# Two-layer retention decoder with a quantized gated stage and routed MLP

A Trainium2 kernel in raw Bass, and a series of changes to it. Each change is traced through the code, then its result is given.

The kernel runs two layers of chunked attention and feed-forward work over four batches, then a quantized gated stage per batch, then an MLP of eight shared chunks and one routed chunk. The sync engine loads weight chunks into `rawA` and `rawB`; ACT copies each into the high half of `WA` or `WB`, and DVE subtracts to make the low half, so that the tensor engine can multiply with both halves. ACT and DVE move PSUM results into SBUF, where ACT, DVE and Pool split them the same way, and DVE adds the outputs into the resident `X`. Each compute engine has fixed lists of steps per item, each step increments a semaphore once, and `at(item, steps, name)` turns a step into the count to wait for. `wa_lo`, `wb_lo` and `b2_added` each also receive one early increment from a memset, so a wait for chunk `gc`'s low half is written `gc + 2`.

## The inputs

The reference program's inputs, by name, type and shape:

~~~text
x: float32 [4, 512, 512]
fside_BxS2xS2_0: float32 [4, 512, 512]
ctx_1024: float32 [4, 512, 256]
L0_attn_Wq: float32 [2, 512, 512]
L0_attn_Wk: float32 [2, 512, 512]
L0_attn_Wv: float32 [2, 512, 512]
L0_attn_Wg: float32 [2, 512, 512]
L0_attn_Wo: float32 [2, 512, 512]
L0_attn_gn_gamma: float32 [2, 512]
L0_attn_gn_beta: float32 [2, 512]
L0_attn_W1: float32 [2, 512, 2048]
L0_attn_b1: float32 [2, 2048]
L0_attn_W2: float32 [2, 2048, 512]
L0_attn_b2: float32 [2, 512]
L0_attn_ln_gamma: float32 [512]
L0_attn_ln_beta: float32 [512]
L0_ffn_router_weight: float32 [8, 512]
L0_ffn_sh_gate: float32 [2048, 512]
L0_ffn_sh_up: float32 [2048, 512]
L0_ffn_sh_down: float32 [512, 2048]
L0_ffn_r_gate: float32 [256, 512]
L0_ffn_r_up: float32 [256, 512]
L0_ffn_r_down: float32 [512, 256]
~~~

## The kernel

This version passes the check below. Parts that the changes do not touch are left out, as marked.

~~~python
import concourse.bass as bass
from concourse import mybir
from contextlib import ExitStack
P = 128
BATCH, SEQ, DIM = 4, 512, 512
LAYERS, HEADS, FF = 2, 8, 2048
HEAD = DIM // HEADS
KT = DIM // P
TT = SEQ // P
CHUNKS = 4
FT = FF // CHUNKS // P
INTER, MOE = 2048, 256
GW = 256
GCH = INTER // GW
QO = 512
QI = QO // 2
EXPERTS = 8
EPS = 1e-5
QEPS = 1e-6
QMAX = 127.0
MAGIC = 1.5 * 2 ** 23
SHARED = INTER // GW
MASK_AT = [0, 512, 896, 1152]
SCOLS = 1280
GROUPS = [(0, 0, 512), (512, 1, 384), (896, 2, 384)]
I_DVE = ["stats", "aggr", "vareps", "xn"]
LN_DVE = ["stats", "aggr", "vareps", "xn", "lo0", "lo1", "lo2", "lo3"]
LN_POOL = ["rstd", "hi0", "hi1", "hi2", "hi3"]
LN_PE = ["t0", "t1", "t2", "t3"]
LN_ACT = ["x0", "x1", "x2", "x3"]
A_PE = ["v", "q", "k", "g", "vt", "s0", "s1", "s2", "s3", "s4", "s5", "y"]
A_ACT = ["v", "q", "k", "g", "s0", "s1", "s2", "s3", "s4", "s5"]
A_DVE = ["q", "k", "v", "s0", "s1", "s2", "s3", "s4", "s5", "y", "ysum", "ymean", "yc", "ysq", "yvar", "yn"]
A_POOL = ["vhi", "vlo", "s0", "s1", "s2", "s3", "s4", "s5", "ysq", "rstd"]
AT_PE = ["t", "o0", "o1", "o2", "o3"]
AT_ACT = ["t", "hi"]
AT_DVE = ["lo", "o0", "o1", "o2", "o3"]
AT_POOL = ["gate"]
F_PE = ["h0", "h1", "h2", "h3"]
F_ACT = ["h0", "h1", "h2", "h3"]
F_DVE = ["lo0", "lo1", "lo2", "lo3"]
F_POOL = ["hi0", "hi1", "hi2", "hi3"]
FT_PE = ["o0", "o1", "o2", "o3"]
FT_DVE = ["o0", "o1", "o2", "o3"]
QK = {1: KT, 2: QI // P}
Q_PE = [n + s for s in "12" for k in [QK[int(s)]] for n in
        [f"x{j}_" for j in range(k)] + [f"w{j}_" for j in range(k)] + ["row_s_", "row_r_"]
        + [f"xq{j}_" for j in range(k)] + ["scale_row_"] + [f"wq{j}_" for j in range(k)]
        + [f"o{t}_" for t in range(TT)]]
Q_ACT = [n + s for s in "12" for k in [QK[int(s)]] for n in
         ["row_s_", "xq_", "xT_", "scale_row_", "wq_", "wT_"] + ["silu_"] * (s == "1")]
Q_DVE = ["x0", "stats", "aggr", "vareps", "xn"] + [n + s for s in "12" for k in [QK[int(s)]] for n in
         [f"x{j}_" for j in range(k)] + [f"w{j}_" for j in range(k)]
         + ["xmax_", "wmax_", "winv_", "ratio_", "s_", "rs_", "diag_", "xs_", "xabs_", "xscale_", "xrecip_", "xmul_", "xq_",
            "wabs_", "wscale_", "wrecip_", "diagw_", "wmul_", "wq_"]
         + [f"o{t}_" for t in range(TT)] + (["a_"] if s == "1" else ["add_"])]
Q_POOL = ["rstd"] + [n + s for s in "12" for n in ["s_", "ws_"]]
G_PE = ["g0", "u0", "g1", "u1"]
G_ACT = ["g0", "g1"]
G_DVE = ["p0", "p1", "lo0", "lo1"]
G_POOL = ["hi0", "hi1"]
GT_PE = ["o0", "o1", "o2", "o3"]
GT_DVE = ["o0", "o1", "o2", "o3"]
R_DVE = ["weights", "logits", "top", "gap", "den", "rden", "w2", "comb"]
def at(item, steps, name):
    return item * len(steps) + (steps.index(name) + 1)
def decoder_kernel(nc, x, wa_attn, wb_attn, wa_ffn, wb_ffn, params, b2, consts, decay,
                   q_w, q_ctx, wa_mlp, wb_mlp, router, out):
    f32, f32r, bf16 = mybir.dt.float32, mybir.dt.float32r, mybir.dt.bfloat16
    ALU = mybir.AluOpType
    ACT = mybir.ActivationFunctionType
    AX = mybir.AxisListType
    with ExitStack() as ctx:
        def sb(name, shape, dt):
            return ctx.enter_context(nc.sbuf_tensor(name, shape, dt))
        def sem(name):
            return ctx.enter_context(nc.semaphore(name))
        X = sb("resid", [P, BATCH * TT, DIM], f32)
        XT = sb("xT", [P, 2, BATCH, KT, SEQ], f32r)
        WA = sb("w_in", [P, 2, 2048], f32r)
        WB = sb("w_out", [P, 2, 2048], f32r)
        rawA = sb("raw_in", [P, 2048], f32)
        rawB = sb("raw_out", [P, 2048], f32)
        OP = sb("operands", [P, 8192], f32r)
        WK = sb("work", [P, 3584], f32)
# ... lines 86 to 105 left out
        bank = [ctx.enter_context(nc.psum_tensor(f"bank{i}", [P, 512], f32)) for i in range(8)]
# ... lines 107 to 109 left out
        R = sb("router", [P, 2, KT, EXPERTS], f32r)
# ... lines 111 to 124 left out
        G = OP[:, 0:4096].rearrange("p (i s f n) -> p i s f n", i=2, s=2, f=2)
# ... lines 126 to 130 left out
        S = OP[:, 3072:3072 + 4 * SCOLS].rearrange("p (r s n) -> p r s n", r=2, s=2)
        gated = WB[:, :, 1536:2048]
        wq4 = WA[:, :, :].rearrange("p s (r k n) -> p s r k n", r=4, k=KT)
        H = OP[:, :].rearrange("p (i s f n) -> p i s f n", i=2, s=2, f=FT)
# ... lines 135 to 168 left out
        def f(ap):
            return ap.bitcast(f32)
# ... lines 171 to 177 left out
        LOADS = 16 * 5
        GITEM = (SHARED + 1) * BATCH
        ADEPTH = LAYERS * 2 * CHUNKS
        LN_LAST = LAYERS * 2 * BATCH
        NITEM = CHUNKS * BATCH
        @block.sync
        def _(sp):
            sp.dma_start(prm[:, :], params).then_inc(loaded, 16)
            sp.dma_start(ident[:, :], consts[:, 0:P]).then_inc(loaded, 16)
            sp.dma_start(causal[:, :], consts[:, P:2 * P]).then_inc(loaded, 16)
            sp.dma_start(dec[:, :, :, :, :].rearrange("p a b c d -> p (a b c d)"), decay).then_inc(loaded, 16)
            sp.dma_start(Rraw[:, :, :].rearrange("p k n -> p (k n)"), router).then_inc(loaded, 16)
            for b in range(BATCH):
                sp.dma_start(X[:, b * TT:(b + 1) * TT, :],
                             x[b * SEQ:(b + 1) * SEQ, :].rearrange("(t p) n -> p t n", p=P)).then_inc(x_in[b], 16)
            def load_w(w_a, cols_a, w_b, cols_b, j, chunk):
                sp.wait_ge(wa_lo, chunk + 1)
                sp.dma_start(rawA[:, 0:cols_a], w_a[bass.ds(j, 1), :, :].rearrange("o p n -> p (o n)")).then_inc(rawA_in, 16)
                sp.wait_ge(wb_lo, chunk + 1)
                sp.dma_start(rawB[:, 0:cols_b], w_b[bass.ds(j, 1), :, :].rearrange("o p n -> p (o n)")).then_inc(rawB_in, 16)
            with sp.Fori(0, LAYERS) as layer:
                sp.wait_ge(b2_added, layer * BATCH + 1)
                sp.dma_start(b2row[:, :], b2[bass.ds(layer, 1), :].rearrange("o n -> (o n)").partition_broadcast(P)).then_inc(b2_in, 16)
                with sp.Fori(0, CHUNKS) as c:
                    load_w(wa_attn, 2048, wb_attn, 512, layer * CHUNKS + c, layer * 2 * CHUNKS + c)
                with sp.Fori(0, CHUNKS) as c:
                    load_w(wa_ffn, 2048, wb_ffn, 2048, layer * CHUNKS + c, layer * 2 * CHUNKS + CHUNKS + c)
            sp.wait_ge(ft_dve, LAYERS * NITEM * len(FT_DVE))
            def load_quant(b):
                sp.dma_start(rawB[:, :].rearrange("p (t n) -> p t n", t=TT),
                             x[bass.ds(b * SEQ, SEQ), :].rearrange("(t p) n -> p t n", p=P)).then_inc(x0_in, 16)
                sp.dma_start(rawA[:, :], q_w[bass.ds(b, 1), :, :].rearrange("o p n -> p (o n)")).then_inc(q_in, 16)
                sp.dma_start(WK[:, 0:1024], q_ctx[bass.ds(b, 1), :, :].rearrange("o p n -> p (o n)")).then_inc(qc_in, 16)
            load_quant(0)
            with sp.Fori(1, BATCH) as b:
                sp.wait_ge(q_dve, b * len(Q_DVE))
                load_quant(b)
            sp.wait_ge(q_dve, BATCH * len(Q_DVE))
            with sp.Fori(0, SHARED + 1) as j:
                load_w(wa_mlp, 2048, wb_mlp, 1024, j, ADEPTH + j)
            for b in range(BATCH):
                sp.wait_ge(gt_dve, at(SHARED * BATCH + b, GT_DVE, "o3"))
                sp.dma_start(out[b * SEQ:(b + 1) * SEQ, :].rearrange("(t p) n -> p t n", p=P),
                             X[:, b * TT:(b + 1) * TT, :]).then_inc(out_done, 16)
            sp.wait_ge(out_done, 16 * BATCH)
        @block.tensor
        def _(pe):
            pe.wait_ge(loaded, LOADS)
            pe.wait_ge(halves, 5)
            def ln_transpose(n, free):
                pe.wait_ge(ln_dve, at(n, LN_DVE, "xn"))
                for k in range(KT):
                    if k < 2:
                        if free:
                            free(k)
                    else:
                        pe.wait_ge(ln_act, at(n, LN_ACT, f"x{k - 2}"))
                    for t in range(TT):
                        mm = pe.transpose(bank[k % 2][:, t * P:(t + 1) * P], xn[:, t, k * P:(k + 1) * P], ident[:, :])
                    mm.then_inc(ln_pe, 1)
            def xt_ready(n):
                pe.wait_ge(ln_dve, at(n, LN_DVE, "lo3"))
# ... lines 240 to 314 left out
                    split_product(pe, bank[6 + t % 2][:, :],
                                  (gated[:, 0, t * P:(t + 1) * P], gated[:, 1, t * P:(t + 1) * P]),
                                  (WB[:, 0, 0:DIM], WB[:, 1, 0:DIM]), True, True).then_inc(at_pe, 1)
            def attn_chunk(base, gc, ln0):
                chunk0 = ln0 is not None
                pe.wait_ge(wa_hi, gc + 1)
                pe.wait_ge(wa_lo, gc + 2)
                for b in range(BATCH):
                    i = base + b
                    first = chunk0 and b == 0
                    if chunk0:
                        xt_ready(ln0 + b)
                    attn_head(b, i, chunk0, ln0, first)
                    if not first:
                        attn_out_transpose(i - 1)
                    attn_rest(i, first)
                    if not first:
                        attn_out(i - 1, chunk0 and b == 1)
                    attn_values(i, first)
                    if b == 0:
                        pe.wait_ge(wb_hi, gc + 1)
                        pe.wait_ge(wb_lo, gc + 2)
            def ffn_head(b, i, chunk0, ln0, first):
                for ft in range(FT):
                    if not first:
                        pe.wait_ge(f_act, at(i - 1, F_ACT, f"h{ft}"))
                    for k in range(KT):
                        mm = split_product(pe, bank[ft][:, :], hl(w1, k, slice(ft * P, (ft + 1) * P)), hl(XT, b, k),
                                           k == 0, k == KT - 1)
                    mm.then_inc(f_pe, 1)
                if chunk0 and b + 1 < BATCH:
                    ln_transpose(ln0 + b + 1, lambda k: pe.wait_ge(f_act, at(i, F_ACT, f"h{k}")))
            def ffn_out(b, i, first):
                pe.wait_ge(f_dve, at(i, F_DVE, "lo3"))
                pe.wait_ge(f_pool, at(i, F_POOL, "hi3"))
                for t in range(TT):
                    if t >= 2:
                        pe.wait_ge(ft_dve, at(i, FT_DVE, f"o{t - 2}"))
                    elif not first:
                        pe.wait_ge(ft_dve, at(i - 1, FT_DVE, f"o{t + 2}"))
                    for k in range(FT):
                        mm = split_product(pe, bank[6 + t % 2][:, :], hl(H[:, b % 2], k, slice(t * P, (t + 1) * P)),
                                           hl(w2, k), k == 0, k == FT - 1)
                    mm.then_inc(ft_pe, 1)
            def ffn_chunk(base, gc, ln0):
                chunk0 = ln0 is not None
                pe.wait_ge(wa_hi, gc + 1)
                pe.wait_ge(wa_lo, gc + 2)
                for b in range(BATCH):
                    i = base + b
                    first = chunk0 and b == 0
                    if chunk0:
                        xt_ready(ln0 + b)
                    ffn_head(b, i, chunk0, ln0, first)
                    if not first:
                        ffn_out((b - 1) % BATCH, i - 1, chunk0 and b == 1)
                    if b == 0:
                        pe.wait_ge(wb_hi, gc + 1)
                        pe.wait_ge(wb_lo, gc + 2)
            with pe.Fori(0, LAYERS) as layer:
                base, gc, ln0 = layer * NITEM, layer * 2 * CHUNKS, layer * 2 * BATCH
                ln_transpose(ln0, None)
                attn_chunk(base, gc, ln0)
                with pe.Fori(1, CHUNKS) as c:
                    attn_chunk(base + c * BATCH, gc + c, None)
                attn_out_transpose(base + NITEM - 1)
                attn_out(base + NITEM - 1, False)
                pe.wait_ge(at_dve, at(base + NITEM - 1, AT_DVE, "o3"))
                ln_transpose(ln0 + BATCH, None)
                ffn_chunk(base, gc + CHUNKS, ln0 + BATCH)
# ... lines 385 to 387 left out
            def quant_stage(b, s):
                K = QK[s]
                W = w_rows[s]
                if s == 1:
                    pe.wait_ge(q_dve, at(b, Q_DVE, "xn"))
                else:
                    pe.wait_ge(q_dve, at(b, Q_DVE, "a_1"))
                for k in range(K):
                    if k >= 2:
                        pe.wait_ge(q_dve, at(b, Q_DVE, f"x{k - 2}_{s}"))
                    for t in range(TT):
                        mm = pe.transpose(bank[k % 2][:, t * P:(t + 1) * P], xrows[:, t, k * P:(k + 1) * P], ident[:, :])
                    mm.then_inc(q_pe, 1)
                pe.wait_ge([q_in, qc_in][s - 1], 16 * (b + 1))
                for k in range(K):
                    if k >= 2:
                        pe.wait_ge(q_dve, at(b, Q_DVE, f"w{k - 2}_{s}"))
                    for t in range(TT):
                        mm = pe.transpose(bank[6 + k % 2][:, t * P:(t + 1) * P], W[:, t, k * P:(k + 1) * P], ident[:, :])
                    mm.then_inc(q_pe, 1)
                pe.wait_ge(q_dve, at(b, Q_DVE, f"diag_{s}"))
                for a in range(2):
                    for k in range(K):
                        mm = pe.matmul(bank[2 + a][:, k * P:(k + 1) * P], ones[:, :], diag[:, a, k, :], start=True, stop=True)
                    mm.then_inc(q_pe, 1)
                pe.wait_ge(q_act, at(b, Q_ACT, f"xq_{s}"))
                for k in range(K):
                    for t in range(TT):
# ... lines 416 to 418 left out
                    mm.then_inc(q_pe, 1)
                pe.wait_ge(q_dve, at(b, Q_DVE, f"diagw_{s}"))
                for k in range(4):
                    mm = pe.matmul(bank[2][:, k * P:(k + 1) * P], ones[:, :], diag[:, 0, k, :], start=True, stop=True)
                mm.then_inc(q_pe, 1)
                pe.wait_ge(q_act, at(b, Q_ACT, f"wq_{s}"))
                for k in range(K):
                    for t in range(4):
                        mm = pe.transpose([bank[6], bank[7], bank[3], bank[0]][k].bitcast(bf16)[:, t * P:(t + 1) * P],
                                          qrow[:, t, k * P:(k + 1) * P], identb[:, :])
                    mm.then_inc(q_pe, 1)
                pe.wait_ge(q_act, at(b, Q_ACT, f"wT_{s}"))
                for t in range(TT):
                    if t >= 2:
                        pe.wait_ge(q_dve, at(b, Q_DVE, f"o{t - 2}_{s}"))
                    for k in range(K):
                        mm = pe.matmul(bank[4 + t % 2][:, :], xT_q[:, k, t * P:(t + 1) * P], wT_q[:, k, :],
# ... lines 436 to 456 left out
            def mlp_out(b, i, first):
                pe.wait_ge(g_dve, at(i, G_DVE, "lo1"))
                for t in range(TT):
                    if t >= 2:
                        pe.wait_ge(gt_dve, at(i, GT_DVE, f"o{t - 2}"))
                    elif not first:
                        pe.wait_ge(gt_dve, at(i - 1, GT_DVE, f"o{t + 2}"))
                    for k in range(2):
                        mm = split_product(pe, bank[6 + t % 2][:, :], hl(G[:, b % 2], k, slice(t * P, (t + 1) * P)),
                                           hl(wd, k), k == 0, k == 1)
                    mm.then_inc(gt_pe, 1)
            def mlp_chunk(base, gc, chunk0):
                pe.wait_ge(wa_hi, gc + 1)
                pe.wait_ge(wa_lo, gc + 2)
                for b in range(BATCH):
                    i = base + b
                    first = chunk0 and b == 0
                    if chunk0:
                        xt_ready(LN_LAST + b)
                    mlp_head(b, i, chunk0, first)
                    if not first:
                        mlp_out((b - 1) % BATCH, i - 1, chunk0 and b == 1)
                    if b == 0:
                        pe.wait_ge(wb_hi, gc + 1)
                        pe.wait_ge(wb_lo, gc + 2)
            pe.wait_ge(q_dve, BATCH * len(Q_DVE))
            ln_transpose(LN_LAST, None)
            mlp_chunk(0, ADEPTH, True)
            with pe.Fori(1, SHARED) as j:
                mlp_chunk(j * BATCH, ADEPTH + j, False)
            pe.wait_ge(r_hi, 1)
# ... lines 488 to 497 left out
        def _(act):
            act.wait_ge(loaded, LOADS)
            def split_in(gc, last_use):
                act.wait_ge(rawA_in, 16 * (gc + 1))
                last_use()
                act.activation(WA[:, 0, :], rawA[:, :], ACT.Copy).then_inc(wa_hi, 1)
            def split_out(gc, cols, last_use):
                act.wait_ge(rawB_in, 16 * (gc + 1))
                last_use()
                act.activation(WB[:, 0, 0:cols], rawB[:, 0:cols], ACT.Copy).then_inc(wb_hi, 1)
            def ln_affine(n):
                for k in range(KT):
                    act.wait_ge(ln_pe, at(n, LN_PE, f"t{k}"))
                    if k >= 2:
                        act.wait_ge(ln_dve, at(n, LN_DVE, f"lo{k - 2}"))
# ... lines 513 to 515 left out
            def attn_chunk(base, gc, ln0, lc):
                chunk0 = ln0 is not None
                split_in(gc, lambda: None if chunk0 else act.wait_ge(a_pe, at(base - 1, A_PE, "g")))
                for b in range(BATCH):
                    i = base + b
                    first = chunk0 and b == 0
                    act.wait_ge(a_pe, at(i, A_PE, "v"))
                    act.activation(vraw, bank[0][:, :], ACT.Copy).then_inc(a_act, 1)
                    if b == 1:
                        attn_columns(lc)
                    act.wait_ge(a_pe, at(i, A_PE, "q"))
                    act.activation(qT[:, 0, :], bank[1][:, :], ACT.Copy).then_inc(a_act, 1)
                    act.wait_ge(a_pe, at(i, A_PE, "k"))
                    act.activation(kT[:, 0, :], bank[0][:, :], ACT.Copy).then_inc(a_act, 1)
                    act.wait_ge(a_pe, at(i, A_PE, "g"))
                    if not (chunk0 and b < 2):
                        act.wait_ge(at_pool, at(i - 2, AT_POOL, "gate"))
                    act.activation(sg[:, b % 2, :], bank[1][:, :], ACT.Silu).then_inc(a_act, 1)
                    if chunk0 and b + 1 < BATCH:
                        ln_affine(ln0 + b + 1)
                    if not first:
                        attn_tail_t(i - 1, lc - 1 if b == 0 else lc)
                    for g in range(6):
                        col, m0, n = GROUPS[g // 2]
                        act.wait_ge(a_pe, at(i, A_PE, f"s{g}"))
                        act.activation(S[:, g % 2, 0, col:col + n], bank[2 + g % 2][:, 0:n], ACT.Copy).then_inc(a_act, 1)
                        if g == 1 and not first:
                            attn_tail_hi(i - 1)
                    if b == 0:
                        split_out(gc, DIM, lambda: None if chunk0 else act.wait_ge(at_pe, at(i - 1, AT_PE, "o3")))
            def attn_columns(lc):
                act.activation(gncol[:, :], gn[:, :, bass.ds(lc, 1)].rearrange("p a o -> p (a o)"), ACT.Copy).then_inc(gn_col, 1)
# ... lines 548 to 555 left out
            def ffn_chunk(base, gc, ln0, lc):
                chunk0 = ln0 is not None
                def inputs_used():
                    if not chunk0:
                        act.wait_ge(f_pe, at(base - 1, F_PE, "h3"))
                        act.wait_ge(f_act, at(base - 1, F_ACT, "h3"))
                split_in(gc, inputs_used)
                act.activation(b1col[:, :], b1[:, bass.ds(lc, 1), :].rearrange("p o f -> p (o f)"), ACT.Copy).then_inc(b1_col, 1)
                act.wait_ge(b1_col, lc + 1)
                for b in range(BATCH):
                    i = base + b
                    first = chunk0 and b == 0
                    for ft in range(FT):
                        act.wait_ge(f_pe, at(i, F_PE, f"h{ft}"))
                        if not first:
                            act.wait_ge(f_dve, at(i - 1, F_DVE, f"lo{ft}"))
                            act.wait_ge(f_pool, at(i - 1, F_POOL, f"hi{ft}"))
                        act.activation(hid[:, ft, :], bank[ft][:, :], ACT.Gelu_apprx_tanh,
                                       bias=b1col[:, ft:ft + 1]).then_inc(f_act, 1)
                    if chunk0 and b + 1 < BATCH:
                        ln_affine(ln0 + b + 1)
                    if b == 0:
                        split_out(gc, 2048, lambda: None if chunk0 else act.wait_ge(ft_pe, at(i - 1, FT_PE, "o3")))
            with act.Fori(0, LAYERS) as layer:
                base, gc, ln0 = layer * NITEM, layer * 2 * CHUNKS, layer * 2 * BATCH
# ... lines 581 to 590 left out
            def quant_stage(b, s):
                K = QK[s]
                D = K * P
                W = w_rows[s]
                act.wait_ge(q_pe, at(b, Q_PE, f"row_s_{s}"))
                act.activation(row[:, 0:D], bank[2][:, 0:D], ACT.Copy).then_inc(q_act, 1)
                act.wait_ge(q_pe, at(b, Q_PE, f"row_r_{s}"))
                act.wait_ge(q_dve, at(b, Q_DVE, f"xq_{s}"))
                act.activation(qrow[:, :, 0:D], xrows[:, :, 0:D], ACT.Copy, bias=-MAGIC).then_inc(q_act, 1)
                for k in range(K):
# ... lines 601 to 606 left out
                act.activation(row, bank[2][:, :], ACT.Copy).then_inc(q_act, 1)
                act.wait_ge(q_dve, at(b, Q_DVE, f"wq_{s}"))
                act.activation(qrow[:, :, 0:D], W, ACT.Copy, bias=-MAGIC).then_inc(q_act, 1)
                for k in range(K):
# ... lines 611 to 614 left out
                if s == 1:
                    act.wait_ge(q_dve, at(b, Q_DVE, "o3_1"))
                    act.activation(xrows[:, :, 0:QI], hrows[:, :, 0:QI], ACT.Silu).then_inc(q_act, 1)
            with act.Fori(0, BATCH) as b:
                quant_stage(b, 1)
                quant_stage(b, 2)
            def ln_copy(n):
                for k in range(KT):
                    act.wait_ge(ln_pe, at(n, LN_PE, f"t{k}"))
                    if k >= 2:
                        act.wait_ge(ln_dve, at(n, LN_DVE, f"lo{k - 2}"))
                        act.wait_ge(ln_pool, at(n, LN_POOL, f"hi{k - 2}"))
                    act.activation(xtmp[:, k % 2, :], bank[k % 2][:, :], ACT.Copy).then_inc(ln_act, 1)
            def mlp_chunk(base, gc, chunk0):
                split_in(gc, lambda: None if chunk0 else act.wait_ge(g_pe, at(base - 1, G_PE, "u1")))
                for b in range(BATCH):
                    i = base + b
                    for ft in range(2):
                        act.wait_ge(g_pe, at(i, G_PE, f"g{ft}"))
                        if not (chunk0 and b == 0):
                            act.wait_ge(g_dve, at(i - 1, G_DVE, f"lo{ft}"))
                            act.wait_ge(g_pool, at(i - 1, G_POOL, f"hi{ft}"))
                        act.activation(hid[:, ft, :], bank[2 * ft][:, :], ACT.Silu).then_inc(g_act, 1)
                    if chunk0 and b + 1 < BATCH:
                        ln_copy(LN_LAST + b + 1)
                    if b == 0:
                        split_out(gc, 1024, lambda: None if chunk0 else act.wait_ge(gt_pe, at(i - 1, GT_PE, "o3")))
            act.activation(R[:, 0, :, :], Rraw[:, :, :], ACT.Copy).then_inc(r_hi, 1)
            ln_copy(LN_LAST)
# ... lines 644 to 650 left out
        def _(dve):
            dve.wait_ge(loaded, LOADS)
            dve.memset(half[:, :], -0.5).then_inc(halves, 1)
            dve.memset(phalf[:, :], 0.5).then_inc(halves, 1)
            dve.memset(ones[:, :], 1.0).then_inc(halves, 1)
            dve.tensor_copy(identb[:, :], ident[:, :]).then_inc(halves, 1)
            dve.memset(one[:, :], 1.0).then_inc(halves, 1)
            for n, s in enumerate((wa_lo, wb_lo, b2_added)):
                dve.memset(yvar[:, n:n + 1], 0.0).then_inc(s, 1)
            def split_in(gc):
                dve.wait_ge(wa_hi, gc + 1)
                dve.tensor_tensor(WA[:, 1, :], rawA[:, :], f(WA[:, 0, :]), ALU.subtract).then_inc(wa_lo, 1)
            def split_out(gc, cols):
                dve.wait_ge(wb_hi, gc + 1)
                dve.tensor_tensor(WB[:, 1, 0:cols], rawB[:, 0:cols], f(WB[:, 0, 0:cols]), ALU.subtract).then_inc(wb_lo, 1)
            def ln_stats(n, b):
                for t in range(TT):
                    ins = dve.bn_stats(stats[:, t, :], X[:, b * TT + t, :])
                ins.then_inc(ln_dve, 1)
                dve.wait_ge(ln_dve, at(n, LN_DVE, "stats"))
                dve.memset(ve[:, :], 0.0)
                for t in range(TT):
                    ins = dve.bn_aggr(mv[:, t, :], stats[:, t, :])
                ins.then_inc(ln_dve, 1)
                dve.wait_ge(ln_dve, at(n, LN_DVE, "aggr"))
                dve.tensor_scalar(ve[:, :], mv[:, :, 1], EPS, None, ALU.add).then_inc(ln_dve, 1)
                dve.wait_ge(ln_pool, at(n, LN_POOL, "rstd"))
                for t in range(TT):
                    ins = dve.tensor_scalar(xn[:, t, :], X[:, b * TT + t, :], mv[:, t, 0:1], rstd[:, t:t + 1],
                                            ALU.subtract, ALU.mult)
                ins.then_inc(ln_dve, 1)
            def ln_low(n, b):
                for k in range(KT):
                    dve.wait_ge(ln_pool, at(n, LN_POOL, f"hi{k}"))
                    dve.tensor_tensor(XT[:, 1, b, k, :], xtmp[:, k % 2, :], f(XT[:, 0, b, k, :]), ALU.subtract).then_inc(ln_dve, 1)
            def low(dst, full, hi):
                return dve.tensor_tensor(dst, full, f(hi), ALU.subtract)
            def attn_chunk(base, gc, ln0, c):
                chunk0 = ln0 is not None
                split_in(gc)
                for b in range(BATCH):
                    i = base + b
                    first = chunk0 and b == 0
                    dve.wait_ge(a_act, at(i, A_ACT, "q"))
                    low(qT[:, 1, :], bank[1][:, :], qT[:, 0, :]).then_inc(a_dve, 1)
                    dve.wait_ge(a_act, at(i, A_ACT, "k"))
                    low(kT[:, 1, :], bank[0][:, :], kT[:, 0, :]).then_inc(a_dve, 1)
                    if chunk0 and b + 1 < BATCH:
                        ln_stats(ln0 + b + 1, b + 1)
                        ln_low(ln0 + b + 1, b + 1)
                    dve.wait_ge(a_pe, at(i, A_PE, "vt"))
                    dve.tensor_tensor(vdec.rearrange("p (t r n) -> p t r n", t=TT, r=2),
                                      bank[4][:, :].rearrange("p (t r n) -> p t r n", t=TT, r=2),
                                      dec[:, bass.ds(c, 1), 0, :, :].rearrange("p o t r -> p (o t) r").unsqueeze(3).to_broadcast([P, TT, 2, HEAD]),
                                      ALU.mult).then_inc(a_dve, 1)
                    for g in range(6):
                        col, m0, n = GROUPS[g // 2]
                        dve.wait_ge(a_act, at(i, A_ACT, f"s{g}"))
                        low(S[:, g % 2, 1, col:col + n], bank[2 + g % 2][:, 0:n], S[:, g % 2, 0, col:col + n]).then_inc(a_dve, 1)
                        if g == 1 and not first:
                            attn_tail_lo(i - 1)
                    if not first:
                        attn_tail_out(i - 1, (b - 1) % BATCH)
                    if b == 0:
                        split_out(gc, DIM)
                    attn_norm(i, c)
            def attn_norm(i, c):
# ... lines 718 to 731 left out
                dve.wait_ge(a_dve, at(i, A_DVE, "ysq"))
                dve.tensor_scalar(yvar[:, :], yssq[:, :], 1.0 / HEAD, EPS, ALU.mult, ALU.add).then_inc(a_dve, 1)
                dve.wait_ge(a_pool, at(i, A_POOL, "rstd"))
                dve.tensor_tensor(y8, y8, yrs[:, :].unsqueeze(2).to_broadcast([P, 8, HEAD]), ALU.mult).then_inc(a_dve, 1)
            def attn_tail_lo(i):
                dve.wait_ge(at_act, at(i, AT_ACT, "hi"))
                low(gated[:, 1, :], gt, gated[:, 0, :]).then_inc(at_dve, 1)
            def attn_tail_out(i, b):
                for t in range(TT):
                    dve.wait_ge(at_pe, at(i, AT_PE, f"o{t}"))
                    dve.tensor_tensor(X[:, b * TT + t, :], X[:, b * TT + t, :], bank[6 + t % 2][:, :], ALU.add).then_inc(at_dve, 1)
            def ffn_chunk(base, gc, ln0, layer):
                chunk0 = ln0 is not None
                split_in(gc)
                for b in range(BATCH):
                    i = base + b
                    first = chunk0 and b == 0
                    for ft in range(FT):
                        dve.wait_ge(f_pool, at(i, F_POOL, f"hi{ft}"))
                        low(H[:, b % 2, 1, ft, :], hid[:, ft, :], H[:, b % 2, 0, ft, :]).then_inc(f_dve, 1)
                    if chunk0 and b + 1 < BATCH:
                        ln_stats(ln0 + b + 1, b + 1)
                        add_b2(layer, b + 1, ln0 + b + 1)
                        ln_low(ln0 + b + 1, b + 1)
                    if not first:
                        ffn_tail(i - 1, (b - 1) % BATCH)
                    if b == 0:
                        split_out(gc, 2048)
            def ffn_tail(i, b):
                for t in range(TT):
                    dve.wait_ge(ft_pe, at(i, FT_PE, f"o{t}"))
                    dve.tensor_tensor(X[:, b * TT + t, :], X[:, b * TT + t, :], bank[6 + t % 2][:, :], ALU.add).then_inc(ft_dve, 1)
            def add_b2(layer, b, n):
                dve.wait_ge(b2_in, 16 * (layer + 1))
                dve.wait_ge(ln_dve, at(n, LN_DVE, "xn"))
                dve.tensor_tensor(X[:, b * TT:(b + 1) * TT, :], X[:, b * TT:(b + 1) * TT, :],
                                  b2row[:, :].unsqueeze(1).to_broadcast([P, TT, DIM]), ALU.add).then_inc(b2_added, 1)
            for b in range(BATCH):
                dve.wait_ge(x_in[b], 16)
# ... lines 771 to 781 left out
                    Xt = X[:, b * TT + t, :]
                    ins = dve.tensor_scalar(Xt, Xt, mv[:, t, 0:1], rstd[:, t:t + 1], ALU.subtract, ALU.mult)
                ins.then_inc(i_dve, 1)
            dve.wait_ge(i_dve, BATCH * len(I_DVE))
            with dve.Fori(0, LAYERS) as layer:
                base, gc, ln0 = layer * NITEM, layer * 2 * CHUNKS, layer * 2 * BATCH
                ln_stats(ln0, 0)
                ln_low(ln0, 0)
                attn_chunk(base, gc, ln0, 0)
                with dve.Fori(1, CHUNKS) as c:
                    attn_chunk(base + c * BATCH, gc + c, None, c)
                attn_tail_lo(base + NITEM - 1)
                attn_tail_out(base + NITEM - 1, BATCH - 1)
                dve.wait_ge(at_dve, at(base + NITEM - 1, AT_DVE, "o3"))
                ln_stats(ln0 + BATCH, 0)
                add_b2(layer, 0, ln0 + BATCH)
                ln_low(ln0 + BATCH, 0)
                ffn_chunk(base, gc + CHUNKS, ln0 + BATCH, layer)
                with dve.Fori(1, CHUNKS) as c:
                    ffn_chunk(base + c * BATCH, gc + CHUNKS + c, None, layer)
                ffn_tail(base + NITEM - 1, BATCH - 1)
            AX_, AW, WI, RA, S_, RS, XM, XS, XR, WM, WS, WR = range(12)
            def quant_stage(b, s):
                K = QK[s]
                D = K * P
                W = w_rows[s]
                def done(name):
                    dve.wait_ge(q_dve, at(b, Q_DVE, f"{name}_{s}"))
                for k in range(K):
                    dve.wait_ge(q_pe, at(b, Q_PE, f"x{k}_{s}"))
# ... lines 812 to 861 left out
                rounded(W, WR, "wmul")
                dve.wait_ge(q_act, at(b, Q_ACT, f"scale_row_{s}"))
                for t in range(TT):
                    dve.wait_ge(q_pe, at(b, Q_PE, f"o{t}_{s}"))
                    dve.scalar_tensor_tensor(out=hrows[:, t, :], in0=bank[4 + t % 2][:, :], scalar=qs[:, XS, t:t + 1],
                                             in1=row, op0=ALU.mult, op1=ALU.mult).then_inc(q_dve, 1)
            with dve.Fori(0, BATCH) as b:
                Xb = X[:, bass.ds(b * TT, TT), :]
                dve.wait_ge(x0_in, 16 * (b + 1))
                dve.tensor_tensor(Xb, Xb, hrows, ALU.add).then_inc(q_dve, 1)
                dve.wait_ge(q_dve, at(b, Q_DVE, "x0"))
                dve.memset(ve[:, :], 0.0)
                for t in range(TT):
                    ins = dve.bn_stats(stats[:, t, :], X[:, bass.ds(b * TT + t, 1), :].rearrange("p o n -> p (o n)"))
                ins.then_inc(q_dve, 1)
                dve.wait_ge(q_dve, at(b, Q_DVE, "stats"))
                dve.memset(ve[:, :], 0.0)
                for t in range(TT):
                    ins = dve.bn_aggr(mv[:, t, :], stats[:, t, :])
                ins.then_inc(q_dve, 1)
                dve.wait_ge(q_dve, at(b, Q_DVE, "aggr"))
                dve.tensor_scalar(ve[:, :], mv[:, :, 1], EPS, None, ALU.add).then_inc(q_dve, 1)
                dve.wait_ge(q_pool, at(b, Q_POOL, "rstd"))
# ... lines 885 to 888 left out
                quant_stage(b, 1)
                dve.wait_ge(q_act, at(b, Q_ACT, "silu_1"))
                dve.tensor_tensor(xrows[:, :, 0:QI], xrows[:, :, 0:QI], hrows[:, :, QI:QO], ALU.mult).then_inc(q_dve, 1)
                quant_stage(b, 2)
                dve.wait_ge(q_dve, at(b, Q_DVE, "o3_2"))
                dve.tensor_tensor(Xb, Xb, hrows, ALU.add).then_inc(q_dve, 1)
            def mlp_chunk(base, gc, chunk0, routed=False):
                split_in(gc)
                for b in range(BATCH):
                    i = base + b
                    for ft in range(2):
                        dve.wait_ge(g_pe, at(i, G_PE, f"u{ft}"))
                        dve.wait_ge(g_act, at(i, G_ACT, f"g{ft}"))
                        dve.tensor_tensor(hid[:, ft, :], hid[:, ft, :], bank[2 * ft + 1][:, :], ALU.mult).then_inc(g_dve, 1)
                    for ft in range(2):
                        dve.wait_ge(g_pool, at(i, G_POOL, f"hi{ft}"))
                        low(G[:, b % 2, 1, ft, :], hid[:, ft, :], G[:, b % 2, 0, ft, :]).then_inc(g_dve, 1)
                    if chunk0 and b + 1 < BATCH:
                        ln_stats(LN_LAST + b + 1, b + 1)
                        ln_low(LN_LAST + b + 1, b + 1)
                    if not (chunk0 and b == 0):
                        mlp_tail(i - 1, (b - 1) % BATCH, routed and b > 0)
                    if b == 0:
                        split_out(gc, 1024)
            def mlp_tail(i, b, routed):
                for t in range(TT):
                    dve.wait_ge(gt_pe, at(i, GT_PE, f"o{t}"))
                    Xt = X[:, b * TT + t, :]
                    if routed:
                        dve.scalar_tensor_tensor(out=Xt, in0=bank[6 + t % 2][:, :], scalar=rt[:, 5, b * TT + t:b * TT + t + 1],
                                                 in1=Xt, op0=ALU.mult, op1=ALU.add).then_inc(gt_dve, 1)
                    else:
                        dve.tensor_tensor(Xt, Xt, bank[6 + t % 2][:, :], ALU.add).then_inc(gt_dve, 1)
            dve.wait_ge(r_hi, 1)
            dve.tensor_tensor(R[:, 1, :, :], Rraw[:, :, :], f(R[:, 0, :, :]), ALU.subtract).then_inc(r_dve, 1)
            dve.wait_ge(q_dve, BATCH * len(Q_DVE))
            ln_stats(LN_LAST, 0)
            ln_low(LN_LAST, 0)
            mlp_chunk(0, ADEPTH, True)
            with dve.Fori(1, SHARED) as j:
                mlp_chunk(j * BATCH, ADEPTH + j, False)
            dve.wait_ge(r_pe, 1)
            dve.tensor_copy(lg[:, :, :].rearrange("p t n -> p (t n)"), bank[4][:, 0:BATCH * TT * EXPERTS]).then_inc(r_dve, 1)
# ... lines 932 to 949 left out
        def _(pool):
# ... lines 951 to 964 left out
            def attn_chunk(base, ln0):
                chunk0 = ln0 is not None
                for b in range(BATCH):
                    i = base + b
                    if chunk0 and b + 1 < BATCH:
                        ln_high(ln0 + b + 1, b + 1)
                    if not (chunk0 and b == 0):
                        gate(i - 1, (b - 1) % BATCH)
                    pool.wait_ge(a_dve, at(i, A_DVE, "v"))
                    vd = vdec.rearrange("p (t n) -> p t n", t=TT)
                    round_high(vH[:, 0, :, :], vd).then_inc(a_pool, 1)
                    pool.wait_ge(a_pool, at(i, A_POOL, "vhi"))
                    pool.tensor_tensor(vH[:, 1, :, :], vd, f(vH[:, 0, :, :]), ALU.subtract).then_inc(a_pool, 1)
                    for g in range(6):
                        pool.wait_ge(a_dve, at(i, A_DVE, f"s{g}"))
                        c0 = MASK_AT[g // 2]
                        if g < 4:
                            part = S[:, g % 2, :, c0:c0 + P]
                            m = causal[:, :].unsqueeze(1).to_broadcast([P, 2, P])
                        else:
                            part = S[:, g % 2, :, c0:SCOLS].rearrange("p s (m n) -> p s m n", n=P)[:, :, 0:3:2, :]
                            m = causal[:, :].unsqueeze(1).unsqueeze(1).to_broadcast([P, 2, 2, P])
                        pool.tensor_tensor(part, f(part), m, ALU.mult).then_inc(a_pool, 1)
                    pool.wait_ge(a_dve, at(i, A_DVE, "yc"))
                    pool.tensor_tensor(ysq, y, y, ALU.mult).then_inc(a_pool, 1)
                    pool.wait_ge(a_dve, at(i, A_DVE, "yvar"))
                    pool.tensor_tensor(yrs[:, :], yvar[:, :], half[:, :], ALU.pow).then_inc(a_pool, 1)
            def ffn_chunk(base, ln0):
                chunk0 = ln0 is not None
                for b in range(BATCH):
                    i = base + b
                    for ft in range(FT):
                        pool.wait_ge(f_act, at(i, F_ACT, f"h{ft}"))
                        if ft == 0 and not (chunk0 and b < 2):
                            pool.wait_ge(ft_pe, at(i - 2, FT_PE, "o3"))
                        round_high(H[:, b % 2, 0, ft, :], hid[:, ft, :]).then_inc(f_pool, 1)
                    if chunk0 and b + 1 < BATCH:
                        ln_high(ln0 + b + 1, b + 1)
# ... lines 1003 to 1016 left out
            def quant_stage(b, s):
                pool.wait_ge(q_dve, at(b, Q_DVE, f"ratio_{s}"))
                K = QK[s]
                pool.tensor_tensor(qs[:, 4, 0:K], qs[:, 3, 0:K], phalf[:, 0:K], ALU.pow).then_inc(q_pool, 1)
                pool.wait_ge(q_act, at(b, Q_ACT, f"row_s_{s}"))
                W = w_rows[s]
# ... lines 1023 to 1028 left out
            def mlp_chunk(base, chunk0):
                for b in range(BATCH):
                    i = base + b
                    for ft in range(2):
                        pool.wait_ge(g_dve, at(i, G_DVE, f"p{ft}"))
                        if ft == 0 and not (chunk0 and b < 2):
                            pool.wait_ge(gt_pe, at(i - 2, GT_PE, "o3"))
                        round_high(G[:, b % 2, 0, ft, :], hid[:, ft, :]).then_inc(g_pool, 1)
                    if chunk0 and b + 1 < BATCH:
                        ln_high(LN_LAST + b + 1, b + 1)
# ... lines 1039 to 1043 left out
def kernel(**inputs):
# ... lines 1045 to 1047 left out
    I = {k: np.asarray(v) for k, v in inputs.items()}
    def column_blocks(w, n):
        K, N = w.shape
        return w.reshape(K // P, P, N // n, n).transpose(2, 1, 0, 3).reshape(N // n, P, K // P * n)
    def row_blocks(w, k):
        K, N = w.shape
        return w.reshape(K // k, k // P, P, N).transpose(0, 2, 1, 3).reshape(K // k, P, k // P * N)
    def columns(v):
        return v.reshape(-1, P).T
    L = range(LAYERS)
# ... lines 1058 to 1082 left out
    args = [nc.dram_tensor(k, v.shape, mybir.dt.from_np(v.dtype), kind="ExternalInput").ap() for k, v in arrays.items()]
    out = nc.dram_tensor("out_dram", (BATCH * SEQ, DIM), mybir.dt.float32, kind="ExternalOutput").ap()
# ... lines 1085 to 1088 left out
~~~

## The check

Each version is built for the chip and then run in the instruction-level simulator with its race detector on. The run must end, and the outputs must be finite and agree with the reference within bounds. A version can fail by a data race (a PSUM bank conflict among them), a semaphore race, a deadlock, NaN or inf, wrong values, a read of memory that it has not written, or a refusal by the build. The simulator fills memory that was never written with NaN and refuses most reads of bytes that still belong to an earlier tile.

## Change 1, to the kernel above

This one passes the check and is taken as given; a later change starts from it.

~~~diff
--- before.py
+++ after.py
@@ -203,15 +203,13 @@
                 with sp.Fori(0, CHUNKS) as c:
                     load_w(wa_ffn, 2048, wb_ffn, 2048, layer * CHUNKS + c, layer * 2 * CHUNKS + CHUNKS + c)
             sp.wait_ge(ft_dve, LAYERS * NITEM * len(FT_DVE))
-            def load_quant(b):
+            with sp.Fori(0, BATCH) as b:
+                sp.wait_ge(wb_lo, ADEPTH)
+                sp.wait_ge(q_dve, b * len(Q_DVE))
                 sp.dma_start(rawB[:, :].rearrange("p (t n) -> p t n", t=TT),
                              x[bass.ds(b * SEQ, SEQ), :].rearrange("(t p) n -> p t n", p=P)).then_inc(x0_in, 16)
                 sp.dma_start(rawA[:, :], q_w[bass.ds(b, 1), :, :].rearrange("o p n -> p (o n)")).then_inc(q_in, 16)
                 sp.dma_start(WK[:, 0:1024], q_ctx[bass.ds(b, 1), :, :].rearrange("o p n -> p (o n)")).then_inc(qc_in, 16)
-            load_quant(0)
-            with sp.Fori(1, BATCH) as b:
-                sp.wait_ge(q_dve, b * len(Q_DVE))
-                load_quant(b)
             sp.wait_ge(q_dve, BATCH * len(Q_DVE))
             with sp.Fori(0, SHARED + 1) as j:
                 load_w(wa_mlp, 2048, wb_mlp, 1024, j, ADEPTH + j)
~~~

## Change 2, to the kernel above

This one passes the check and is taken as given; a later change starts from it.

~~~diff
--- before.py
+++ after.py
@@ -47,7 +47,7 @@
         [f"x{j}_" for j in range(k)] + [f"w{j}_" for j in range(k)] + ["row_s_", "row_r_"]
         + [f"xq{j}_" for j in range(k)] + ["scale_row_"] + [f"wq{j}_" for j in range(k)]
         + [f"o{t}_" for t in range(TT)]]
-Q_ACT = [n + s for s in "12" for k in [QK[int(s)]] for n in
+Q_ACT = ["copies"] * 0 + [n + s for s in "12" for k in [QK[int(s)]] for n in
          ["row_s_", "xq_", "xT_", "scale_row_", "wq_", "wT_"] + ["silu_"] * (s == "1")]
 Q_DVE = ["x0", "stats", "aggr", "vareps", "xn"] + [n + s for s in "12" for k in [QK[int(s)]] for n in
          [f"x{j}_" for j in range(k)] + [f"w{j}_" for j in range(k)]
@@ -663,7 +663,8 @@
             def split_out(gc, cols):
                 dve.wait_ge(wb_hi, gc + 1)
                 dve.tensor_tensor(WB[:, 1, 0:cols], rawB[:, 0:cols], f(WB[:, 0, 0:cols]), ALU.subtract).then_inc(wb_lo, 1)
-            def ln_stats(n, b):
+            def ln_stats(n, b, after_out):
+                after_out()
                 for t in range(TT):
                     ins = dve.bn_stats(stats[:, t, :], X[:, b * TT + t, :])
                 ins.then_inc(ln_dve, 1)
@@ -696,7 +697,7 @@
                     dve.wait_ge(a_act, at(i, A_ACT, "k"))
                     low(kT[:, 1, :], bank[0][:, :], kT[:, 0, :]).then_inc(a_dve, 1)
                     if chunk0 and b + 1 < BATCH:
-                        ln_stats(ln0 + b + 1, b + 1)
+                        ln_stats(ln0 + b + 1, b + 1, lambda: None)
                         ln_low(ln0 + b + 1, b + 1)
                     dve.wait_ge(a_pe, at(i, A_PE, "vt"))
                     dve.tensor_tensor(vdec.rearrange("p (t r n) -> p t r n", t=TT, r=2),
@@ -750,7 +751,7 @@
                         dve.wait_ge(f_pool, at(i, F_POOL, f"hi{ft}"))
                         low(H[:, b % 2, 1, ft, :], hid[:, ft, :], H[:, b % 2, 0, ft, :]).then_inc(f_dve, 1)
                     if chunk0 and b + 1 < BATCH:
-                        ln_stats(ln0 + b + 1, b + 1)
+                        ln_stats(ln0 + b + 1, b + 1, lambda: None)
                         add_b2(layer, b + 1, ln0 + b + 1)
                         ln_low(ln0 + b + 1, b + 1)
                     if not first:
@@ -785,7 +786,7 @@
             dve.wait_ge(i_dve, BATCH * len(I_DVE))
             with dve.Fori(0, LAYERS) as layer:
                 base, gc, ln0 = layer * NITEM, layer * 2 * CHUNKS, layer * 2 * BATCH
-                ln_stats(ln0, 0)
+                ln_stats(ln0, 0, lambda: None)
                 ln_low(ln0, 0)
                 attn_chunk(base, gc, ln0, 0)
                 with dve.Fori(1, CHUNKS) as c:
@@ -793,7 +794,7 @@
                 attn_tail_lo(base + NITEM - 1)
                 attn_tail_out(base + NITEM - 1, BATCH - 1)
                 dve.wait_ge(at_dve, at(base + NITEM - 1, AT_DVE, "o3"))
-                ln_stats(ln0 + BATCH, 0)
+                ln_stats(ln0 + BATCH, 0, lambda: None)
                 add_b2(layer, 0, ln0 + BATCH)
                 ln_low(ln0 + BATCH, 0)
                 ffn_chunk(base, gc + CHUNKS, ln0 + BATCH, layer)
@@ -904,7 +905,7 @@
                         dve.wait_ge(g_pool, at(i, G_POOL, f"hi{ft}"))
                         low(G[:, b % 2, 1, ft, :], hid[:, ft, :], G[:, b % 2, 0, ft, :]).then_inc(g_dve, 1)
                     if chunk0 and b + 1 < BATCH:
-                        ln_stats(LN_LAST + b + 1, b + 1)
+                        ln_stats(LN_LAST + b + 1, b + 1, lambda: None)
                         ln_low(LN_LAST + b + 1, b + 1)
                     if not (chunk0 and b == 0):
                         mlp_tail(i - 1, (b - 1) % BATCH, routed and b > 0)
@@ -922,7 +923,7 @@
             dve.wait_ge(r_hi, 1)
             dve.tensor_tensor(R[:, 1, :, :], Rraw[:, :, :], f(R[:, 0, :, :]), ALU.subtract).then_inc(r_dve, 1)
             dve.wait_ge(q_dve, BATCH * len(Q_DVE))
-            ln_stats(LN_LAST, 0)
+            ln_stats(LN_LAST, 0, lambda: None)
             ln_low(LN_LAST, 0)
             mlp_chunk(0, ADEPTH, True)
             with dve.Fori(1, SHARED) as j:
~~~

## Change 3, on top of change 2

~~~diff
--- before.py
+++ after.py
@@ -191,27 +191,25 @@
                 sp.dma_start(X[:, b * TT:(b + 1) * TT, :],
                              x[b * SEQ:(b + 1) * SEQ, :].rearrange("(t p) n -> p t n", p=P)).then_inc(x_in[b], 16)
             def load_w(w_a, cols_a, w_b, cols_b, j, chunk):
-                sp.wait_ge(wa_lo, chunk + 1)
+                sp.wait_ge(wa_lo, chunk)
                 sp.dma_start(rawA[:, 0:cols_a], w_a[bass.ds(j, 1), :, :].rearrange("o p n -> p (o n)")).then_inc(rawA_in, 16)
-                sp.wait_ge(wb_lo, chunk + 1)
+                sp.wait_ge(wb_lo, chunk)
                 sp.dma_start(rawB[:, 0:cols_b], w_b[bass.ds(j, 1), :, :].rearrange("o p n -> p (o n)")).then_inc(rawB_in, 16)
             with sp.Fori(0, LAYERS) as layer:
-                sp.wait_ge(b2_added, layer * BATCH + 1)
+                sp.wait_ge(b2_added, layer * BATCH)
                 sp.dma_start(b2row[:, :], b2[bass.ds(layer, 1), :].rearrange("o n -> (o n)").partition_broadcast(P)).then_inc(b2_in, 16)
                 with sp.Fori(0, CHUNKS) as c:
                     load_w(wa_attn, 2048, wb_attn, 512, layer * CHUNKS + c, layer * 2 * CHUNKS + c)
                 with sp.Fori(0, CHUNKS) as c:
                     load_w(wa_ffn, 2048, wb_ffn, 2048, layer * CHUNKS + c, layer * 2 * CHUNKS + CHUNKS + c)
             sp.wait_ge(ft_dve, LAYERS * NITEM * len(FT_DVE))
-            def load_quant(b):
+            with sp.Fori(0, BATCH) as b:
+                sp.wait_ge(wb_lo, ADEPTH)
+                sp.wait_ge(q_dve, b * len(Q_DVE))
                 sp.dma_start(rawB[:, :].rearrange("p (t n) -> p t n", t=TT),
                              x[bass.ds(b * SEQ, SEQ), :].rearrange("(t p) n -> p t n", p=P)).then_inc(x0_in, 16)
                 sp.dma_start(rawA[:, :], q_w[bass.ds(b, 1), :, :].rearrange("o p n -> p (o n)")).then_inc(q_in, 16)
                 sp.dma_start(WK[:, 0:1024], q_ctx[bass.ds(b, 1), :, :].rearrange("o p n -> p (o n)")).then_inc(qc_in, 16)
-            load_quant(0)
-            with sp.Fori(1, BATCH) as b:
-                sp.wait_ge(q_dve, b * len(Q_DVE))
-                load_quant(b)
             sp.wait_ge(q_dve, BATCH * len(Q_DVE))
             with sp.Fori(0, SHARED + 1) as j:
                 load_w(wa_mlp, 2048, wb_mlp, 1024, j, ADEPTH + j)
@@ -318,7 +316,7 @@
             def attn_chunk(base, gc, ln0):
                 chunk0 = ln0 is not None
                 pe.wait_ge(wa_hi, gc + 1)
-                pe.wait_ge(wa_lo, gc + 2)
+                pe.wait_ge(wa_lo, gc + 1)
                 for b in range(BATCH):
                     i = base + b
                     first = chunk0 and b == 0
@@ -333,7 +331,7 @@
                     attn_values(i, first)
                     if b == 0:
                         pe.wait_ge(wb_hi, gc + 1)
-                        pe.wait_ge(wb_lo, gc + 2)
+                        pe.wait_ge(wb_lo, gc + 1)
             def ffn_head(b, i, chunk0, ln0, first):
                 for ft in range(FT):
                     if not first:
@@ -359,7 +357,7 @@
             def ffn_chunk(base, gc, ln0):
                 chunk0 = ln0 is not None
                 pe.wait_ge(wa_hi, gc + 1)
-                pe.wait_ge(wa_lo, gc + 2)
+                pe.wait_ge(wa_lo, gc + 1)
                 for b in range(BATCH):
                     i = base + b
                     first = chunk0 and b == 0
@@ -370,9 +368,10 @@
                         ffn_out((b - 1) % BATCH, i - 1, chunk0 and b == 1)
                     if b == 0:
                         pe.wait_ge(wb_hi, gc + 1)
-                        pe.wait_ge(wb_lo, gc + 2)
+                        pe.wait_ge(wb_lo, gc + 1)
             with pe.Fori(0, LAYERS) as layer:
                 base, gc, ln0 = layer * NITEM, layer * 2 * CHUNKS, layer * 2 * BATCH
+                pe.wait_ge(ft_dve, layer * NITEM * len(FT_DVE))
                 ln_transpose(ln0, None)
                 attn_chunk(base, gc, ln0)
                 with pe.Fori(1, CHUNKS) as c:
@@ -467,7 +466,7 @@
                     mm.then_inc(gt_pe, 1)
             def mlp_chunk(base, gc, chunk0):
                 pe.wait_ge(wa_hi, gc + 1)
-                pe.wait_ge(wa_lo, gc + 2)
+                pe.wait_ge(wa_lo, gc + 1)
                 for b in range(BATCH):
                     i = base + b
                     first = chunk0 and b == 0
@@ -478,7 +477,7 @@
                         mlp_out((b - 1) % BATCH, i - 1, chunk0 and b == 1)
                     if b == 0:
                         pe.wait_ge(wb_hi, gc + 1)
-                        pe.wait_ge(wb_lo, gc + 2)
+                        pe.wait_ge(wb_lo, gc + 1)
             pe.wait_ge(q_dve, BATCH * len(Q_DVE))
             ln_transpose(LN_LAST, None)
             mlp_chunk(0, ADEPTH, True)
@@ -655,8 +654,6 @@
             dve.memset(ones[:, :], 1.0).then_inc(halves, 1)
             dve.tensor_copy(identb[:, :], ident[:, :]).then_inc(halves, 1)
             dve.memset(one[:, :], 1.0).then_inc(halves, 1)
-            for n, s in enumerate((wa_lo, wb_lo, b2_added)):
-                dve.memset(yvar[:, n:n + 1], 0.0).then_inc(s, 1)
             def split_in(gc):
                 dve.wait_ge(wa_hi, gc + 1)
                 dve.tensor_tensor(WA[:, 1, :], rawA[:, :], f(WA[:, 0, :]), ALU.subtract).then_inc(wa_lo, 1)
@@ -676,6 +673,7 @@
                 dve.wait_ge(ln_dve, at(n, LN_DVE, "aggr"))
                 dve.tensor_scalar(ve[:, :], mv[:, :, 1], EPS, None, ALU.add).then_inc(ln_dve, 1)
                 dve.wait_ge(ln_pool, at(n, LN_POOL, "rstd"))
+                dve.wait_ge(ln_pe, at(n - 1, LN_PE, "t3"))
                 for t in range(TT):
                     ins = dve.tensor_scalar(xn[:, t, :], X[:, b * TT + t, :], mv[:, t, 0:1], rstd[:, t:t + 1],
                                             ALU.subtract, ALU.mult)
@@ -786,6 +784,7 @@
             dve.wait_ge(i_dve, BATCH * len(I_DVE))
             with dve.Fori(0, LAYERS) as layer:
                 base, gc, ln0 = layer * NITEM, layer * 2 * CHUNKS, layer * 2 * BATCH
+                dve.wait_ge(ft_dve, layer * NITEM * len(FT_DVE))
                 ln_stats(ln0, 0, lambda: None)
                 ln_low(ln0, 0)
                 attn_chunk(base, gc, ln0, 0)
~~~

The change removes the memsets that first increment `wa_lo`, `wb_lo` and `b2_added`, lowers the waits on them by one, folds `load_quant` into a loop, and adds waits on `ft_dve` and `ln_pe`. Two things are to be checked: whether every wait on the three semaphores still stands for the same finished split or add, and whether the added waits can always be met by work issued before them.

`wa_lo`, `wb_lo` and `b2_added` each lose their one memset increment, which leaves one per `split_in`, `split_out` and `add_b2`. `load_w` at `chunk` then waits for splits 0 to chunk - 1, the last users of the raw buffer; at chunk 16 the quantized stage is the last user, and `sp.wait_ge(q_dve, BATCH * len(Q_DVE))` stands ahead. The tensor engine's six waits at `gc + 1` count splits 0 to `gc`. `layer * BATCH` is 4 for layer 1, the four adds that read the old `b2row`. The loop's `wb_lo` at 16 equals the layers' 16 `split_out` calls, and its later passes wait for 65 `q_dve` steps per batch, ending in `add_2`.

`ft_dve` is asked for 0 and then 64. DVE issues layer 0's 16 * 4 adds before its own wait, and `ln_transpose` on the tensor engine already needs layer 1's `xn`, which DVE issues after those adds. `at(n - 1, LN_PE, "t3")` is 4n, so 0 for the first norm. For every later n, DVE issues `ln_low` of n - 1 ahead of `ln_stats` of n, and its `lo3` consumes the `xtmp` values that ACT produces behind `t3`. So `t3` needs no DVE step behind the new wait.

Verdict: it passes the check.

Result: the version passed the check.

## Change 4, on top of change 1

~~~diff
--- before.py
+++ after.py
@@ -316,7 +316,7 @@
             def attn_chunk(base, gc, ln0):
                 chunk0 = ln0 is not None
                 pe.wait_ge(wa_hi, gc + 1)
-                pe.wait_ge(wa_lo, gc + 2)
+                pe.wait_ge(wa_lo, gc + 1)
                 for b in range(BATCH):
                     i = base + b
                     first = chunk0 and b == 0
~~~

The change lowers the `wa_lo` wait at the head of the tensor engine's `attn_chunk` from `gc + 2` to `gc + 1`. Two things are to be checked: whether the `wb_lo` wait left at `gc + 2` still stands for the finished low half of `WB`, and whether `wa_lo` at `gc + 1`, counting all its increments, means that chunk `gc`'s `WA[:, 1, :]` is written before the products read it.

The memset loop gives `wa_lo` and `wb_lo` one increment each before any split. `pe.wait_ge(wb_lo, gc + 2)` at the end of `b == 0` therefore counts the memset and the `WB` splits 0 to `gc`, and the chunk's first `attn_out` is issued at the next `b`, behind it. The `WB` half is ordered.

For chunk 0 the lowered wait asks `wa_lo` for 1, and the memset alone supplies that; `split_in(0)` supplies the second increment. Two other printed waits in `attn_chunk` stand ahead of the products. `wa_hi` at 1 is ACT's write of `WA[:, 0, :]`. `xt_ready(ln0 + b)` asks for `lo3` of norm 0, and DVE issues `ln_low(ln0, 0)` before it enters `attn_chunk`, so `split_in` stands behind that step in DVE's order.

All three can be met while no instruction has written `WA[:, 1, :]`. The products of the first head then read the low half of chunk 0's input weights, memory that holds nothing yet. On a chip they would multiply by whatever bytes lay there.

Verdict: it reads memory that it has not written, or goes out of bounds.

Result: the version read memory that it had not written, or went out of bounds.

~~~text
RuntimeError: Attempt to read data for sbuf tensor w_in (id: 8) accessed memory that's uninitialized
~~~

## Change 5, on top of change 3

~~~diff
--- before.py
+++ after.py
@@ -203,13 +203,15 @@
                 with sp.Fori(0, CHUNKS) as c:
                     load_w(wa_ffn, 2048, wb_ffn, 2048, layer * CHUNKS + c, layer * 2 * CHUNKS + CHUNKS + c)
             sp.wait_ge(ft_dve, LAYERS * NITEM * len(FT_DVE))
-            with sp.Fori(0, BATCH) as b:
-                sp.wait_ge(wb_lo, ADEPTH)
-                sp.wait_ge(q_dve, b * len(Q_DVE))
+            def load_quant(b):
                 sp.dma_start(rawB[:, :].rearrange("p (t n) -> p t n", t=TT),
                              x[bass.ds(b * SEQ, SEQ), :].rearrange("(t p) n -> p t n", p=P)).then_inc(x0_in, 16)
                 sp.dma_start(rawA[:, :], q_w[bass.ds(b, 1), :, :].rearrange("o p n -> p (o n)")).then_inc(q_in, 16)
                 sp.dma_start(WK[:, 0:1024], q_ctx[bass.ds(b, 1), :, :].rearrange("o p n -> p (o n)")).then_inc(qc_in, 16)
+            load_quant(0)
+            with sp.Fori(1, BATCH) as b:
+                sp.wait_ge(q_dve, b * len(Q_DVE))
+                load_quant(b)
             sp.wait_ge(q_dve, BATCH * len(Q_DVE))
             with sp.Fori(0, SHARED + 1) as j:
                 load_w(wa_mlp, 2048, wb_mlp, 1024, j, ADEPTH + j)
~~~

The change restores the `load_quant` function, calling it for batch 0 without the `wb_lo` and `q_dve` waits and for later batches after the `q_dve` wait alone. Two things are to be checked: whether the preceding `ft_dve` wait orders the last reads of `rawA`, `rawB` and `WK` before `load_quant(0)`, and whether `q_dve` at `b * len(Q_DVE)` covers all reads of the previous batch's loads.

The version it starts from has no memset on `wa_lo` or `wb_lo`, so `ffn_chunk` at chunk 15 waits for 16 on each, which is splits 0 to 15. `sp.wait_ge(ft_dve, LAYERS * NITEM * len(FT_DVE))` asks for 128 adds, and chunk 15's adds consume products issued behind those two waits. Each split waits on `wa_hi` or `wb_hi`, so both ACT and DVE have read `rawA` and `rawB`. The products also wait for `hi3` and `lo3`, so no feed-forward step remains to use `WK`. The removed `wb_lo` wait at 16 is already implied, and the removed first `q_dve` wait was at 0.

Batches 1 to 3 keep their waits for 65, 130 and 195, since `Q_DVE` has 65 steps per batch. The last step, `add_2`, waits on `o3_2`. That step needs the tensor engine's `o3_2` product, which needs `wT_2` on ACT. The `q_act` count at `wT_2` contains `wq_1` and `wq_2`, ACT's reads of both weight loads, and the `q_pe` count at `o3_2` contains their transposes. Step `x0`, which reads the loaded x, is the batch's first. The three destinations are free when each call writes them.

Verdict: it passes the check.

Result: the version passed the check.
